# A change to a kernel

A Trainium2 kernel in raw Bass. Each change is traced through the code before it is run; then its result is given, and at the end why.

## The inputs

From the reference program:

~~~python
kernel_name = 'mk_flamingo_gated_d2_seqx_r8_1b5a06'
~~~

The reference program's inputs, by name, type and shape:

~~~text
x: float32 [8, 128, 512]
ctx_4096: float32 [8, 128, 512]
itok_BxS2_0_2047: int32 [8, 128]
g_xattn: float32 [2]
g_ffn: float32 [2]
L0_ffn_gate: float32 [8, 16]
L0_ffn_kernel: float32 [512, 512]
L0_ffn_bias: float32 [512]
L0_ffn_lora_A: float32 [16, 32, 512]
L0_ffn_lora_B: float32 [16, 512, 32]
L0_ffn_lora_A_shared: float32 [32, 512]
L0_ffn_lora_B_shared: float32 [512, 32]
L1_xattn_Wq: float32 [512, 512]
L1_xattn_Wk: float32 [512, 128]
L1_xattn_Wv: float32 [512, 128]
L1_xattn_Wo: float32 [512, 512]
L1_ffn_W_base: float32 [512, 512]
L1_ffn_b_base: float32 [512]
L1_ffn_W_gate: float32 [8, 512]
L1_ffn_W_thr: float32 [1, 512]
L1_ffn_b_thr: float32 [1]
L1_ffn_A: float32 [8, 16, 512]
L1_ffn_B: float32 [8, 512, 16]
~~~

## The kernel

This version passes the check below. Parts that the changes do not touch are left out, as marked.

~~~python
from contextlib import ExitStack
import concourse.bass as bass
import numpy as np
from concourse import mybir
ALU = mybir.AluOpType
ACT = mybir.ActivationFunctionType
AX = mybir.AxisListType
F32 = mybir.dt.float32
F32R = mybir.dt.float32r
I32 = mybir.dt.int32
P = 128
B = 8
D = 512
KC = D // P
SLOTS = 4
GROUPS = B // SLOTS
NL, R0 = 16, 32
H, G, DH = 32, 8, 16
REP = H // G
E, R1 = 8, 16
ER = E * R1
HGW = ER + E + 2
EPS = 1e-5
ROPE_THETA = 10000.0
BANKS = 8
class PsumRing:
    def __init__(self, setup, loop):
        self.place, self.before, self.count = {}, {}, [0] * BANKS
        last = self.assign(setup, False, [None] * BANKS)
        before = list(self.count)
# ... lines 31 to 48 left out
    def bank(self, name):
        return self.place[name][0]
    def nth(self, name, it):
        b, n, in_loop = self.place[name]
        return it * self.per[b] + n if in_loop else n
def setup_uses():
    u = [("GREP",)] + [("AEFF", c) for c in range(KC)] + [("LBT", c) for c in range(KC)]
    u += [("BEFF", h) for h in range(GROUPS)] + [("WBT", c) for c in range(KC)]
    u += [("AST",), ("BST",)] + [("AGT", c) for c in range(KC)] + [("MBT",)]
    return u
def loop_uses():
    u = [("CT", s) for s in range(SLOTS)]
    u += [("XT0", 0), ("XT0", 1), ("KV", 0), ("SIM", 0), ("XT0", 2), ("SIM", 1), ("XT0", 3), ("SIM", 2), ("SIM", 3),
          ("CTX0", 0), ("CTX0", 1), ("KV", 1), ("CTX0", 2), ("CTX0", 3), ("XT1", 0), ("XT1", 1), ("KV", 2),
          ("AX", 0), ("FFN0", 0), ("XT1", 2), ("FFN0", 1), ("XT1", 3), ("KV", 3), ("AX", 1), ("FFN0", 2), ("XT2", 0),
          ("FFN0", 3), ("XT2", 1), ("Q", 0), ("KT", 0), ("Q", 1), ("QN", 0), ("XT2", 2)]
    for s in range(SLOTS + 1):
        if s:
            u.append(("MT", s - 1))
        if s == 1:
            u.append(("XT2", 3))
        if s >= 3:
            u.append(("XT3", s - 3))
        if s >= 2:
            u += [("UT", s - 2, 0), ("UT", s - 2, 1)]
        if s < SLOTS:
            u += [("QT", s, gp) for gp in range(G // 2)]
        if 2 <= s < SLOTS:
            u.append(("CNT", s - 2))
        for g in range(G):
            if s:
                u.append(("S2", s - 1, g))
            if s < SLOTS:
                u.append(("S1", s, g))
            if s == SLOTS and g == 1:
                u.append(("CNT", s - 2))
            if s >= 2 and g == (5 if s == SLOTS else 2):
                u.append(("WO", s - 2))
            if s and g == 5:
                u.append(("PV", s - 1, 0))
        if s + 2 < SLOTS:
            u.append(("Q", s + 2))
        if s == 3:
            u += [("HG", 0), ("BASE", 0)]
        if s + 1 < SLOTS:
            u += [("KT", s + 1), ("QN", s + 1)]
        if s == SLOTS:
            u.append(("HG", 1))
        if s:
            u.append(("PV", s - 1, 1))
    u += [("XT3", 2), ("UT", 3, 0), ("UT", 3, 1), ("BASE", 1), ("HWT", 0), ("HWT", 1), ("CNT", 3), ("HG", 2),
          ("WO", 3), ("BASE", 2), ("XT3", 3), ("FREE", 0), ("FREE", 1), ("HG", 3), ("BASE", 3),
          ("HWT", 2), ("HWT", 3), ("FREE", 2), ("FREE", 3)]
    return u
HT_ORDER = ([("XT1", 0), ("XT1", 1), ("XT1", 2), ("XT1", 3), ("XT2", 0), ("XT2", 1), ("XT2", 2), ("XT2", 3)]
            + [("CNT", 0), ("XT3", 0), ("CNT", 1), ("XT3", 1), ("CNT", 2), ("XT3", 2), ("CNT", 3), ("XT3", 3)])
HT_SIDE = {("XT1", 0): 0, ("XT1", 1): 1, ("XT1", 2): 0, ("XT1", 3): 1, ("XT2", 0): 0, ("XT2", 1): 1, ("XT2", 2): 1,
           ("XT2", 3): 1, ("CNT", 0): 0, ("CNT", 1): 0, ("CNT", 2): 0, ("XT3", 0): 1, ("XT3", 1): 1, ("XT3", 2): 0,
           ("CNT", 3): 1, ("XT3", 3): 0}
XB3_ORDER = (1, 2, 0, 3)
GATE_STEPS = 10
MAX_ROW = 96
def build(nc, x, ctx, pos, g_xattn, g_ffn, gate, w0, bias0, lora_a, lora_b, lora_as, lora_bs,
          wq, wk, wv, wo, w_base, b_base, w_gate, w_thr, b_thr, moe_a, moe_b, out):
    ring = PsumRing(setup_uses(), loop_uses())
    with ExitStack() as stack:
        def sb(name, shape, dt=F32):
            return stack.enter_context(nc.sbuf_tensor(name, [P] + shape, dt))
        def sem(name):
            return stack.enter_context(nc.semaphore(name))
        stack.enter_context(nc.allow_non_contiguous_dma(reason="small tables and LoRA factors"))
        ident = sb("ident", [P])
        mask_r = sb("mask_r", [R0])
        mask_g = sb("mask_g", [2])
# ... lines 123 to 149 left out
        X = sb("X", [SLOTS, D])
        XB = sb("XB", [SLOTS, D])
        C = sb("C", [SLOTS, D])
        V1 = sb("V1", [SLOTS, G, 32])
        KO = sb("KO", [SLOTS, G * DH])
        XN = sb("XN", [2, D])
        HT = sb("HT", [2, KC, 2, P], F32R)
        KT1 = sb("KT1", [2, 2, G * DH])
        KS = sb("KS", [G // 2, 2, 2, 32])
        QN = sb("QN", [2, REP * P], F32R)
        sel_q = sb("sel_q", [G // 2, 6, 32], F32R)
        PR = sb("PR", [SLOTS, P])
        QT = sb("QT", [2, G // 2, REP * P], F32R)
        KBD = sb("KBD", [2, G // 2, 2, P], F32R)
        NM = sb("NM", [REP, G])
        NMHL = sb("NMHL", [REP, 2 * G])
        PT = sb("PT", [G, REP * P])
        CU = sb("CU", [2, REP * P])
        RS = sb("RS", [2, REP, REP])
        AXT = sb("AXT", [2, 2, P], F32R)
        HWT = sb("HWT", [2, 2, P], F32R)
# ... lines 171 to 181 left out
        QO = XB[:, 1]
# ... lines 183 to 193 left out
        psum = [stack.enter_context(nc.psum_tensor(f"bank{n}", [P, 512], F32)) for n in range(BANKS)]
        filled = [sem(f"filled{n}") for n in range(BANKS)]
# ... lines 196 to 214 left out
        ht_hi, ht_lo, acat_hi, acat_lo, braw_ready, bcat_hi, bcat_lo, axt_hi, axt_lo, xb_ready = (
            sem(n) for n in ("ht_hi", "ht_lo", "acat_hi", "acat_lo", "braw_ready", "bcat_hi", "bcat_lo", "axt_hi",
                             "axt_lo", "xb_ready"))
        (k_prod, ko_ready, v_ready, ks_hi, ks_lo, kbd_ready, q_prod, qo_ready, qn_hi, qn_lo, qt_done,
         max1_done, nm_hi, nm_lo, max_rows, max_copied, exp1_done, cu_by_act, cu_by_dve, rs_ready, cn_ready) = (
             sem(n) for n in (
                 "k_prod", "ko_ready", "v_ready", "ks_hi", "ks_lo", "kbd_ready", "q_prod", "qo_ready", "qn_hi",
                 "qn_lo", "qt_done", "max1_done", "nm_hi", "nm_lo", "max_rows", "max_copied", "exp1_done",
                 "cu_by_act", "cu_by_dve", "rs_ready", "cn_ready"))
        hg_ready, base_done, gate_args, gate_exp, gate_step, hw_ready, hwt_hi, hwt_lo, xb3_ready = (
            sem(n) for n in ("hg_ready", "base_done", "gate_args", "gate_exp", "gate_step", "hw_ready", "hwt_hi",
                             "hwt_lo", "xb3_ready"))
        def filled_at(name, it=0):
            return filled[ring.bank(name)], ring.nth(name, it) + 1
        def drained(name, it=0):
            step, s = name[0], (name[1] if len(name) > 1 else 0)
            return {
                "GREP": lambda: (gate_rep_done, 1),
                "LBT": lambda: (lbt_done, s + 1),
                "AEFF": lambda: (aeff_done, s + 1),
                "BEFF": lambda: (beff_done, s + 1),
                "AST": lambda: (ast_lo, 1),
                "BST": lambda: (braw_shared, 2),
                "AGT": lambda: (agt_lo, s + 1),
                "MBT": lambda: (mbt_lo, 1),
                "WBT": lambda: (wb_lo, s + 1),
                "CT": lambda: (ct_ready, slot_n(s, it)),
                "XT0": lambda: (xt0_ready, slot_n(s, it)),
                "SIM": lambda: (exp0_done, slot_n(s, it)),
                "CTX0": lambda: (resid_done, ln_n(0, s, it)),
                "KV": lambda: (v_ready, slot_n(s, it)),
                "XT1": lambda: (ht_lo, ht_n(name, it)),
                "AX": lambda: (axt_lo, pair_n(s, it)),
                "FFN0": lambda: (resid_done, ln_n(1, s, it)),
                "XT2": lambda: (ht_lo, ht_n(name, it)),
                "Q": lambda: (q_prod, 2 * slot_n(s, it)),
                "KT": lambda: (kbd_ready, 2 * slot_n(s, it)),
                "QN": lambda: (qn_lo, slot_n(s, it)),
                "QT": lambda: (qt_done, it * (G // 2) * SLOTS + (G // 2 * s + name[2] + 1)),
                "MT": lambda: (max_rows, slot_n(s, it)),
                "S1": lambda: (max1_done, it * G * SLOTS + (G * s + name[2] + 1)),
                "S2": lambda: (exp1_done, it * G * SLOTS + (G * s + name[2] + 1)),
                "PV": lambda: (cu_by_dve if name[2] else cu_by_act, slot_n(s, it)),
                "UT": lambda: (cn_ready, it * 2 * SLOTS + (2 * s + name[2] + 1)),
                "CNT": lambda: (ht_lo, ht_n(name, it)),
                "WO": lambda: (resid_done, ln_n(2, s, it)),
                "XT3": lambda: (ht_lo, ht_n(name, it)),
                "HG": lambda: (hg_ready, slot_n(s, it)),
                "BASE": lambda: (resid_done, ln_n(3, s, it)),
                "HWT": lambda: (hwt_lo, slot_n(s, it)),
            }[step]()
        def pair_n(p, it):
            return it * (SLOTS // 2) + (p + 1)
        def ln_n(layer, s, it):
            return it * 4 * SLOTS + (layer * SLOTS + s + 1)
        def ht_n(name, it):
            return it * len(HT_ORDER) + (HT_ORDER.index(name) + 1)
        def xb3_n(s, it):
            return it * SLOTS + (XB3_ORDER.index(s) + 1)
        def slot_n(s, it):
            return it * SLOTS + (s + 1)
        block = stack.enter_context(nc.Block())
        @block.sync
        def _(sp):
# ... lines 279 to 305 left out
            sp.wait_ge(wo_lo, 1)
            for s in range(SLOTS):
                sp.dma_start(C[:, s], ctx[s]).then_inc(ctx_in[s], 16)
            def copy_max_rows(it):
                rows = slice(MAX_ROW, MAX_ROW + 2 * G)
                for s in range(SLOTS):
                    sp.wait_ge(max_rows, slot_n(s, it))
                    sp.dma_start(QT[rows, s % 2, 1:G // 2].bitcast(F32), QT[rows, s % 2, 0:1].bitcast(F32).to_broadcast(
                        [2 * G, G // 2 - 1, REP * P])).then_inc(max_copied, 16)
            def store_group(it):
                for s in range(SLOTS):
                    sp.wait_ge(resid_done, ln_n(3, s, it))
                    sp.dma_start(out[it * SLOTS + s], XB[:, s]).then_inc(out_stored[s], 16)
            with sp.Fori(0, GROUPS - 1, 1) as it:
                for s in range(SLOTS):
                    sp.wait_ge(*filled_at(("CTX0", s), it))
                    sp.dma_start(C[:, s], ctx[(it + 1) * SLOTS + s]).then_inc(ctx_in[s], 16)
                copy_max_rows(it)
                for s in XB3_ORDER:
                    sp.wait_ge(xb3_ready, xb3_n(s, it))
                    sp.wait_ge(xn_ready, ln_n(3, s, it))
                    sp.dma_start(X[:, s], x[(it + 1) * SLOTS + s]).then_inc(x_in[s], 16)
                store_group(it)
            copy_max_rows(GROUPS - 1)
            store_group(GROUPS - 1)
            for s in range(SLOTS):
                sp.wait_ge(out_stored[s], 16 * (GROUPS + 1))
        @block.gpsimd
        def _(pool):
# ... lines 335 to 370 left out
            def ln_scale(layer, s, it):
                pool.wait_ge(ln_var, ln_n(layer, s, it))
                pool.tensor_tensor(ve[:, s % 2], mv[:, s % 2, 1:2], eps_t[:], ALU.add).then_inc(ln_eps, 1)
                pool.wait_ge(ln_eps, ln_n(layer, s, it))
                pool.tensor_tensor(rstd[:, s % 2], ve[:, s % 2], half_neg[:], ALU.pow).then_inc(ln_rstd, 1)
# ... lines 376 to 383 left out
            def rotate(dst, a, b, done):
                pool.tensor_tensor(dst[0], a[0], b[1], ALU.add).then_inc(done, 1)
                pool.tensor_tensor(dst[1], a[1], b[0], ALU.add).then_inc(done, 1)
            def k_add(s, it):
                pool.wait_ge(k_prod, 2 * slot_n(s, it))
                a, b = (KT1[:, s % 2, j].rearrange("p (g h d) -> p h g d", g=G, h=2) for j in range(2))
                o = KO[:, s].rearrange("p (g h d) -> p h g d", g=G, h=2)
                rotate([o[:, 0], o[:, 1]], [a[:, 0], a[:, 1]], [b[:, 0], b[:, 1]], ko_ready)
            def k_lo(s, it):
                pool.wait_ge(ks_hi, slot_n(s, it))
                pool.tensor_tensor(KS[:, :, 0, 1], KO[:, s].rearrange("p (g n) -> p g n", n=32), KS[:, :, 0, 0],
                                   ALU.subtract).then_inc(ks_lo, 1)
            def q_add(s, it):
                pool.wait_ge(q_prod, 2 * slot_n(s, it))
                if s:
                    pool.wait_ge(*filled_at(("QN", s - 1), it))
                a, b = (qr[:, j].rearrange("p (g r h d) -> p h g r d", g=G, r=REP, h=2) for j in range(2))
                o = QO.rearrange("p (r g h d) -> p h g r d", g=G, r=REP, h=2)
                rotate([o[:, 0], o[:, 1]], [a[:, 0], a[:, 1]], [b[:, 0], b[:, 1]], qo_ready)
            with pool.Fori(0, GROUPS, 1) as it:
# ... lines 404 to 418 left out
                ln_scale(2, 1, it)
                k_add(3, it)
                ln_scale(2, 2, it)
                ln_scale(2, 3, it)
                k_lo(0, it)
                q_add(0, it)
                for s in range(SLOTS + 1):
                    if s + 1 < SLOTS:
                        q_add(s + 1, it)
                        k_lo(s + 1, it)
                    if s >= 2:
                        ln_scale(3, s - 2, it)
                pool.wait_ge(*filled_at(("QN", SLOTS - 1), it))
                add_bias(1, 1, it)
                add_bias(1, 2, it)
# ... lines 434 to 438 left out
        def _(act):
# ... lines 440 to 450 left out
            def copy(out_ap, in_ap):
                return act.activation(out_ap, in_ap, ACT.Copy)
# ... lines 453 to 479 left out
            def hi_of_transposed(name, it):
                act.wait_ge(*filled_at(name, it))
                copy(HT[:, 0, :, HT_SIDE[name]], psum[ring.bank(name)][:].rearrange("p (c t) -> p c t", c=KC)
                     ).then_inc(ht_hi, 1)
            def exp0(s, it):
                act.wait_ge(max0_ready, slot_n(s, it))
                act.activation(PR[:, s], psum[ring.bank(("SIM", s))][:, 0:P], ACT.Exp, bias=smx[:, s, 0:1],
                               accum_out=smx[:, s, 1:2]).then_inc(exp0_done, 1)
# ... lines 488 to 495 left out
            def b_cat_hi(p, it):
                act.wait_ge(braw_ready, 2 * pair_n(p, it))
                copy(b_cat[:, 0], b_raw[:]).then_inc(bcat_hi, 1)
            def keys_hi(s, it):
                act.wait_ge(ko_ready, 2 * slot_n(s, it))
                if s:
                    act.wait_ge(*filled_at(("KT", s - 1), it))
                copy(KS[:, :, :, 0].bitcast(F32R), KO[:, s].rearrange("p (g n) -> p g n", n=32).unsqueeze(2)
                     .to_broadcast([P, G // 2, 2, 32])).then_inc(ks_hi, 1)
# ... lines 505 to 512 left out
            def key_blocks(s, it):
                act.wait_ge(*filled_at(("KT", s), it))
                for g2 in range(2):
                    act.activation(KBD[:, s % 2, :, g2], psum[ring.bank(("KT", s))][:].rearrange(
                        "p (g t) -> p g t", g=G // 2), ACT.Copy, scale=mask_g[:, g2:g2 + 1]).then_inc(kbd_ready, 1)
            def max_into_queries(s, it):
                act.wait_ge(*filled_at(("MT", s), it))
                copy(QT[MAX_ROW:MAX_ROW + 2 * G, s % 2, 0], psum[ring.bank(("MT", s))][0:2 * G]).then_inc(max_rows, 1)
            def queries_hi(s, it):
                act.wait_ge(*filled_at(("QN", s), it))
                copy(QN[:, 0], psum[ring.bank(("QN", s))][:]).then_inc(qn_hi, 1)
            def experts_to_sbuf(s, it):
                act.wait_ge(*filled_at(("HG", s), it))
                copy(hgs[s // 2][:, s % 2], psum[ring.bank(("HG", s))][:, 0:HGW]).then_inc(hg_ready, 1)
            def gate_exponentials(p, it):
                act.wait_ge(gate_args, 2 * pair_n(p, it))
                act.activation(gt[:, 2 * p:2 * p + 2], gt[:, 2 * p:2 * p + 2], ACT.Exp).then_inc(gate_exp, 1)
            def hi_of_experts(s, it):
                act.wait_ge(*filled_at(("HWT", s), it))
                copy(HWT[:, s % 2, 0], psum[ring.bank(("HWT", s))][:, 0:P]).then_inc(hwt_hi, 1)
            with act.Fori(0, GROUPS, 1) as it:
# ... lines 534 to 560 left out
                hi_of_transposed(("XT2", 0), it)
                hi_of_transposed(("XT2", 1), it)
                key_blocks(0, it)
                queries_hi(0, it)
                hi_of_transposed(("XT2", 2), it)
                for s in range(SLOTS + 1):
                    if s:
                        max_into_queries(s - 1, it)
                    if s == 1:
                        hi_of_transposed(("XT2", 3), it)
                    if s >= 3:
                        hi_of_transposed(("XT3", s - 3), it)
                    if s < SLOTS:
                        for gp in range(G // 2):
                            act.wait_ge(*filled_at(("QT", s, gp), it))
                            copy(QT[:, s % 2, gp], psum[ring.bank(("QT", s, gp))][:]).then_inc(qt_done, 1)
                    if 2 <= s < SLOTS:
                        hi_of_transposed(("CNT", s - 2), it)
                    if s:
                        for g in range(G):
# ... lines 581 to 583 left out
                            if g == 1 and s == SLOTS:
                                hi_of_transposed(("CNT", s - 2), it)
                            if g == 3 and s + 1 < SLOTS:
                                keys_hi(s + 1, it)
                    if s == 0:
                        keys_hi(1, it)
                    if s:
                        act.wait_ge(*filled_at(("PV", s - 1, 0), it))
                        copy(CU[:, 0], psum[ring.bank(("PV", s - 1, 0))][:]).then_inc(cu_by_act, 1)
                    if s == 3:
                        experts_to_sbuf(0, it)
                    if s + 1 < SLOTS:
                        queries_hi(s + 1, it)
                        key_blocks(s + 1, it)
                experts_to_sbuf(1, it)
                hi_of_transposed(("XT3", 2), it)
                gate_exponentials(0, it)
# ... lines 601 to 610 left out
        def _(dve):
            def recip(out_ap, in_ap):
                return dve.reciprocal(out_ap, in_ap)
# ... lines 614 to 618 left out
            def rope(ins):
                step[0] += 1
                ins.then_inc(rope_step, 1)
                dve.wait_ge(rope_step, step[0])
# ... lines 623 to 627 left out
            dve.tensor_reduce(mask_g[MAX_ROW:P], ident[MAX_ROW:P, MAX_ROW:P].rearrange("p (q g) -> p g q", g=2), AX.X,
                              ALU.add).then_inc(masks_made, 1)
            dve.wait_ge(*filled_at(("GREP",)))
            dve.tensor_copy(gate_rep[:].rearrange("p k b -> p (k b)"), psum[ring.bank(("GREP",))][:, 0:KC * B]
                            ).then_inc(gate_rep_done, 1)
            for first, n, scale in ((0, 2, DH ** -0.5), (2, 2, 0.0), (4, 1, DH ** -0.5), (5, 1, 0.0)):
                blocks = ident[:].rearrange("p (g n) -> p g n", n=32).unsqueeze(2).to_broadcast([P, G // 2, n, 32])
                dve.tensor_scalar(sel_q[:, :, first:first + n], blocks, scale, None, ALU.mult).then_inc(masks_made, 1)
            dve.wait_ge(tables_made, 2 + DH // 2)
            dve.wait_ge(pos_in, 16)
            rope(dve.tensor_copy(pos_f[:], pos_i[:]))
# ... lines 639 to 652 left out
            def minus_hi(lo_ap, whole, hi_ap):
                return dve.tensor_tensor(lo_ap, whole, hi_ap.bitcast(F32), ALU.subtract)
# ... lines 655 to 697 left out
            def ln_normalize(layer, s, it):
                dve.wait_ge(ln_rstd, ln_n(layer, s, it))
                if s >= 2:
                    dve.wait_ge(*filled_at((f"XT{layer}", s - 2), it))
                elif layer:
                    dve.wait_ge(*filled_at((f"XT{layer - 1}", s + 2), it))
                dve.tensor_scalar(XN[:, s % 2], X[:, s], mv[:, s % 2, 0:1], rstd[:, s % 2], ALU.subtract,
                                  ALU.mult).then_inc(xn_ready, 1)
            def lo_of_transposed(name, it):
                dve.wait_ge(ht_hi, ht_n(name, it))
                side = HT_SIDE[name]
                minus_hi(HT[:, 1, :, side], psum[ring.bank(name)][:].rearrange("p (c t) -> p c t", c=KC),
                         HT[:, 0, :, side]).then_inc(ht_lo, 1)
# ... lines 711 to 748 left out
            def b_cat_lo(p, it):
                dve.wait_ge(bcat_hi, pair_n(p, it))
                minus_hi(b_cat[:, 1], b_raw[:], b_cat[:, 0]).then_inc(bcat_lo, 1)
# ... lines 752 to 769 left out
            def q_products(s, it):
                dve.wait_ge(*filled_at(("Q", s), it))
                if s:
                    dve.wait_ge(qo_ready, 2 * slot_n(s - 1, it))
                rotate_products(psum[ring.bank(("Q", s))][:], qr[:, 0], qr[:, 1], H, s, it, q_prod)
            def queries_lo(s, it):
                dve.wait_ge(qn_hi, slot_n(s, it))
                minus_hi(QN[:, 1], psum[ring.bank(("QN", s))][:], QN[:, 0]).then_inc(qn_lo, 1)
            def negative_max(s, it):
                dve.wait_ge(max1_done, it * G * SLOTS + G * (s + 1))
                dve.tensor_copy(NMHL[:, :, 0:G].bitcast(F32R), NM[:]).then_inc(nm_hi, 1)
                dve.wait_ge(nm_hi, slot_n(s, it))
                dve.tensor_tensor(NMHL[:, :, G:2 * G], NM[:], NMHL[:, :, 0:G], ALU.subtract).then_inc(nm_lo, 1)
            def attention_rows(s, half, it):
                name = ("UT", s, half)
                n = it * 2 * SLOTS + (2 * s + half + 1)
                dve.wait_ge(*filled_at(name, it))
                u = psum[ring.bank(name)][:].rearrange("p (r j w) -> p r j w", r=REP, j=REP)
                recip(RS[:, half], u[:, :, :, DH]).then_inc(rs_ready, 1)
                dve.wait_ge(rs_ready, n)
                o = cn[:, half * (D // 2):(half + 1) * (D // 2)].rearrange("p (j r d) -> p r j d", j=REP, r=REP)
                dve.tensor_tensor(o, u[:, :, :, 0:DH], RS[:, half].unsqueeze(3).to_broadcast([P, REP, REP, DH]),
                                  ALU.mult).then_inc(cn_ready, 1)
            with dve.Fori(0, GROUPS, 1) as it:
# ... lines 794 to 848 left out
                ln_normalize(2, 2, it)
                q_products(0, it)
                ln_normalize(2, 3, it)
                queries_lo(0, it)
                lo_of_transposed(("XT2", 2), it)
                q_products(1, it)
                for s in range(SLOTS + 1):
                    if s >= 2:
                        attention_rows(s - 2, 0, it)
                        attention_rows(s - 2, 1, it)
                    if s == 1:
                        lo_of_transposed(("XT2", 3), it)
                    if s >= 3:
                        lo_of_transposed(("XT3", s - 3), it)
                    if s >= 2:
# ... lines 864 to 867 left out
                    if s < SLOTS:
                        for g in range(G):
# ... lines 870 to 874 left out
                            dve.tensor_reduce(NM[:, 2 * m:2 * m + 2, 2 * gp:2 * gp + 2],
                                              psum[ring.bank(("S1", s, g))][:].rearrange(
                                                  "p (r g t) -> p r g t", r=2, g=2), AX.X, ALU.max,
                                              negate=True).then_inc(max1_done, 1)
                        negative_max(s, it)
                    if s >= 2:
                        ln_normalize(3, s - 2, it)
                    if s + 1 < SLOTS:
                        queries_lo(s + 1, it)
                    if s:
                        dve.wait_ge(*filled_at(("PV", s - 1, 1), it))
                        dve.tensor_copy(CU[:, 1], psum[ring.bank(("PV", s - 1, 1))][:]).then_inc(cu_by_dve, 1)
                    if s + 2 < SLOTS:
                        q_products(s + 2, it)
                count = [0]
                def gate_op(ins):
                    count[0] += 1
                    ins.then_inc(gate_step, 1)
                    dve.wait_ge(gate_step, it * (SLOTS // 2 * GATE_STEPS) + count[0])
# ... lines 894 to 947 left out
        def _(pe):
# ... lines 949 to 954 left out
            def take(name, it=0, data=lambda it: []):
                before = ring.before[name]
                wait_each(lambda it: ([drained(before, it)] if before is not None else []) + data(it), it)
                return psum[ring.bank(name)]
            def transposes(name, pieces, it=0, data=lambda it: []):
                bank, col = take(name, it, data), 0
                for n, piece in enumerate(pieces):
                    k, m = piece.shape[0], piece.shape[1]
                    last = pe.transpose(bank[0:m, col:col + k], piece, ident[0:k, 0:k])
                    col += k
                last.then_inc(filled[ring.bank(name)], 1)
# ... lines 966 to 1009 left out
            pe.wait_ge(w_kv_in, 32)
            pe.wait_ge(v1_ready, 1)
            pe.wait_ge(max_ones, 1 + G // 2)
            pe.wait_ge(masks_made, 7)
            def contexts(s, it):
                pe.wait_ge(ctx_in[s], 16 * (it + 1))
                transposes(("CT", s), [C[:, s, c * P:(c + 1) * P] for c in range(KC)], it)
            def normalized(layer, s, it):
                pe.wait_ge(xn_ready, ln_n(layer, s, it))
                transposes((f"XT{layer}", s), [XN[:, s % 2, c * P:(c + 1) * P] for c in range(KC)], it)
# ... lines 1020 to 1048 left out
            def queries(s, it):
                side = HT_SIDE[("XT2", s)]
                pe.wait_ge(wq_lo, 1)
                bank = take(("Q", s), it, lambda it: [(ht_lo, ht_n(("XT2", s), it))])
                split_products(bank[:], lambda i, c: HT[:, i, c, side], lambda j, c: wq_s[:, j, c], KC).then_inc(
                    filled[ring.bank(("Q", s))], 1)
            def keys_on_rows(s, it):
                pe.wait_ge(ks_lo, slot_n(s, it))
                transposes(("KT", s), [KS[:, gp].rearrange("p a b n -> p (a b n)") for gp in range(G // 2)], it)
            def queries_to_rows(s, it):
                pe.wait_ge(qo_ready, 2 * slot_n(s, it))
                transposes(("QN", s), [QO[:, r * P:(r + 1) * P] for r in range(REP)], it)
            def queries_on_rows(s, gp, it):
                bank = take(("QT", s, gp), it, lambda it: [(qn_lo, slot_n(s, it))])
                sel = sel_q[:, gp].rearrange("p b n -> p (b n)")
                pe.matmul(bank[:], sel[:, 0:P], QN[:, 0], start=True, stop=False)
                pe.matmul(bank[:], sel[:, 64:64 + P], QN[:, 1], start=False, stop=True).then_inc(
                    filled[ring.bank(("QT", s, gp))], 1)
            def scores_for_max(s, g, it):
                gp, m = g // 2, g % 2
                bank = take(("S1", s, g), it, lambda it: [(kbd_ready, 2 * slot_n(s, it)), drained(("QT", s, gp), it)])
                for r in range(2):
                    col = (2 * m + r) * P
                    mm = pe.matmul(bank[:, r * 2 * P:(r + 1) * 2 * P], QT[:, s % 2, gp, col:col + P],
                                   KBD[:, s % 2, gp].rearrange("p g t -> p (g t)"), start=(r == 0), stop=(r == 1),
                                   skip_group_check=True)
                mm.then_inc(filled[ring.bank(("S1", s, g))], 1)
            def max_on_rows(s, it):
                pe.wait_ge(nm_lo, slot_n(s, it))
                bank = take(("MT", s), it)
                for r in range(REP):
                    mm = pe.transpose(bank[0:2 * G, r * P:(r + 1) * P], NMHL[:, r], ident[:])
                mm.then_inc(filled[ring.bank(("MT", s))], 1)
            def scores_less_max(s, g, it):
                bank = take(("S2", s, g), it, lambda it: [(max_rows, slot_n(s, it)) if g < 2 else
                                                          (max_copied, 16 * slot_n(s, it))])
                pe.matmul(bank[:], KBD[:, s % 2, g // 2, g % 2], QT[:, s % 2, g // 2], start=True, stop=True).then_inc(
                    filled[ring.bank(("S2", s, g))], 1)
            def values(s, half, it):
                bank = take(("PV", s, half), it, lambda it: [
                    (v_ready, slot_n(s, it)), (exp1_done, it * G * SLOTS + (G * s + 4 * (half + 1)))])
                for j in range(4):
                    g = 4 * half + j
                    mm = pe.matmul(bank[32 * j:32 * j + 32], V1[:, s, g], PT[:, g], start=True, stop=True)
                mm.then_inc(filled[ring.bank(("PV", s, half))], 1)
            def values_to_tokens(s, half, it):
                transposes(("UT", s, half), [CU[:, half, r * P:(r + 1) * P] for r in range(REP)], it,
                           lambda it: [(cu_by_dve if half else cu_by_act, slot_n(s, it))])
            def outputs_on_rows(s, it):
                pe.wait_ge(cn_ready, 2 * slot_n(s, it))
                transposes(("CNT", s), [cn[:, c * P:(c + 1) * P] for c in range(KC)], it)
            def attention_out(s, it):
                bank = take(("WO", s), it, lambda it: [(ht_lo, ht_n(("CNT", s), it))])
                side = HT_SIDE[("CNT", s)]
                pe.wait_ge(wo_lo, 1)
                split_products(bank[:], lambda i, c: HT[:, i, c, side], lambda j, c: wo_s[:, j, c], KC).then_inc(
                    filled[ring.bank(("WO", s))], 1)
            def experts_down(s, it):
                side = HT_SIDE[("XT3", s)]
                pe.wait_ge(agt_lo, KC)
                bank = take(("HG", s), it, lambda it: [(ht_lo, ht_n(("XT3", s), it))])
                split_products(bank[:, 0:HGW], lambda i, c: HT[:, i, c, side], lambda j, c: ag_s[:, j, c],
                               KC).then_inc(filled[ring.bank(("HG", s))], 1)
            def base(s, it):
                side = HT_SIDE[("XT3", s)]
                pe.wait_ge(wb_lo, KC)
                split_products(take(("BASE", s), it)[:], lambda i, c: HT[:, i, c, side], lambda j, c: wb_s[:, j, c],
                               KC, last=False)
            def experts_on_rows(s, it):
                pe.wait_ge(hw_ready, slot_n(s, it))
                transposes(("HWT", s), [hgs[s // 2][:, s % 2, 0:ER]], it)
# ... lines 1120 to 1124 left out
            with pe.Fori(0, GROUPS, 1) as it:
# ... lines 1126 to 1154 left out
                normalized(2, 1, it)
                queries(0, it)
                keys_on_rows(0, it)
                queries(1, it)
                queries_to_rows(0, it)
                normalized(2, 2, it)
                for s in range(SLOTS + 1):
                    if s:
                        max_on_rows(s - 1, it)
                    if s == 1:
                        normalized(2, 3, it)
                    if s >= 3:
                        normalized(3, s - 3, it)
                    if s >= 2:
                        values_to_tokens(s - 2, 0, it)
                        values_to_tokens(s - 2, 1, it)
                    if s < SLOTS:
                        for gp in range(G // 2):
                            queries_on_rows(s, gp, it)
                    if 2 <= s < SLOTS:
                        outputs_on_rows(s - 2, it)
                    for g in range(G):
# ... lines 1177 to 1181 left out
                            outputs_on_rows(s - 2, it)
                        if s >= 2 and g == (5 if s == SLOTS else 2):
                            attention_out(s - 2, it)
                        if s and g == 5:
                            values(s - 1, 0, it)
                    if s + 2 < SLOTS:
                        queries(s + 2, it)
                    if s == 3:
                        experts_down(0, it)
                        base(0, it)
                    if s + 1 < SLOTS:
                        keys_on_rows(s + 1, it)
                        queries_to_rows(s + 1, it)
                    if s == SLOTS:
                        experts_down(1, it)
                    if s:
# ... lines 1198 to 1218 left out
_INS = ["x", "ctx_4096", "itok_BxS2_0_2047", "g_xattn", "g_ffn", "L0_ffn_gate", "L0_ffn_kernel", "L0_ffn_bias",
# ... lines 1220 to 1222 left out
def kernel(**inputs):
    import concourse.bacc as bacc
    from concourse.bass_utils import run_bass_kernel_spmd
    nc = bacc.Bacc("TRN2", target_bir_lowering=False, num_devices=1)
    arrays, args = {}, []
    for name in _INS:
        a = np.ascontiguousarray(inputs[name])
        arrays[f"in_{name}"] = a
        args.append(nc.dram_tensor(f"in_{name}", a.shape, mybir.dt.from_np(a.dtype), kind="ExternalInput").ap())
    args.append(nc.dram_tensor("out_0", (B, P, D), F32, kind="ExternalOutput").ap())
    build(nc, *args)
    r = run_bass_kernel_spmd(nc, [arrays], core_ids=[0])
    return r.results[0]["out_0"]
~~~

## The check

Each version is built for the chip and then run in the instruction-level simulator with its race detector on. The run must end, and the outputs must be finite and agree with the reference within bounds. A version can fail by a data race, a semaphore race, a deadlock, NaN or inf, wrong values, a read of memory that it has not written, or a refusal by the build. The simulator fills memory that was never written with NaN and refuses most reads of bytes that still belong to an earlier tile. The race detector takes semaphore waits and drains, with what follows from them, as order. Queue order serves between TensorE's matmuls and transposes, except in the row-tile case below; on another engine it does not order a compute instruction's write after an earlier compute instruction's read, whatever the distance. It also counts as data races, when nothing orders them, two engines on one PSUM bank and 32-partition quadrant, reads included; two matmuls from different row tiles of one tiling mode into one bank and quadrant; and two Pool instructions in which different Q7 cores both read or both write the same 16 partitions, the cores being counted from each operand's start partition. A wait on an engine's compute instruction covers its earlier compute instructions. Most reads of SBUF or PSUM bytes last written under another tensor's name are refused, padding included.

## Change 1, to the kernel above

~~~diff
--- before.py
+++ after.py
@@ -61,18 +61,14 @@
     u += [("XT0", 0), ("XT0", 1), ("KV", 0), ("SIM", 0), ("XT0", 2), ("SIM", 1), ("XT0", 3), ("SIM", 2), ("SIM", 3),
           ("CTX0", 0), ("CTX0", 1), ("KV", 1), ("CTX0", 2), ("CTX0", 3), ("XT1", 0), ("XT1", 1), ("KV", 2),
           ("AX", 0), ("FFN0", 0), ("XT1", 2), ("FFN0", 1), ("XT1", 3), ("KV", 3), ("AX", 1), ("FFN0", 2), ("XT2", 0),
-          ("FFN0", 3), ("XT2", 1), ("Q", 0), ("KT", 0), ("Q", 1), ("QN", 0), ("XT2", 2)]
+          ("FFN0", 3), ("XT2", 1), ("Q", 0), ("KT", 0), ("XT2", 2), ("QN", 0), ("Q", 1), ("XT2", 3), ("Q", 2)]
     for s in range(SLOTS + 1):
         if s:
             u.append(("MT", s - 1))
-        if s == 1:
-            u.append(("XT2", 3))
         if s >= 3:
             u.append(("XT3", s - 3))
         if s >= 2:
             u += [("UT", s - 2, 0), ("UT", s - 2, 1)]
-        if s < SLOTS:
-            u += [("QT", s, gp) for gp in range(G // 2)]
         if 2 <= s < SLOTS:
             u.append(("CNT", s - 2))
         for g in range(G):
@@ -84,14 +80,14 @@
                 u.append(("CNT", s - 2))
             if s >= 2 and g == (5 if s == SLOTS else 2):
                 u.append(("WO", s - 2))
+            if g == 4 and s + 1 < SLOTS:
+                u += [("KT", s + 1), ("QN", s + 1)]
             if s and g == 5:
                 u.append(("PV", s - 1, 0))
-        if s + 2 < SLOTS:
-            u.append(("Q", s + 2))
+        if s == 1:
+            u.append(("Q", 3))
         if s == 3:
             u += [("HG", 0), ("BASE", 0)]
-        if s + 1 < SLOTS:
-            u += [("KT", s + 1), ("QN", s + 1)]
         if s == SLOTS:
             u.append(("HG", 1))
         if s:
@@ -102,12 +98,13 @@
     return u
 HT_ORDER = ([("XT1", 0), ("XT1", 1), ("XT1", 2), ("XT1", 3), ("XT2", 0), ("XT2", 1), ("XT2", 2), ("XT2", 3)]
             + [("CNT", 0), ("XT3", 0), ("CNT", 1), ("XT3", 1), ("CNT", 2), ("XT3", 2), ("CNT", 3), ("XT3", 3)])
-HT_SIDE = {("XT1", 0): 0, ("XT1", 1): 1, ("XT1", 2): 0, ("XT1", 3): 1, ("XT2", 0): 0, ("XT2", 1): 1, ("XT2", 2): 1,
+HT_SIDE = {("XT1", 0): 0, ("XT1", 1): 1, ("XT1", 2): 0, ("XT1", 3): 1, ("XT2", 0): 0, ("XT2", 1): 1, ("XT2", 2): 0,
            ("XT2", 3): 1, ("CNT", 0): 0, ("CNT", 1): 0, ("CNT", 2): 0, ("XT3", 0): 1, ("XT3", 1): 1, ("XT3", 2): 0,
            ("CNT", 3): 1, ("XT3", 3): 0}
 XB3_ORDER = (1, 2, 0, 3)
 GATE_STEPS = 10
 MAX_ROW = 96
+QBUF = 3
 def build(nc, x, ctx, pos, g_xattn, g_ffn, gate, w0, bias0, lora_a, lora_b, lora_as, lora_bs,
           wq, wk, wv, wo, w_base, b_base, w_gate, w_thr, b_thr, moe_a, moe_b, out):
     ring = PsumRing(setup_uses(), loop_uses())
@@ -157,9 +154,8 @@
         KT1 = sb("KT1", [2, 2, G * DH])
         KS = sb("KS", [G // 2, 2, 2, 32])
         QN = sb("QN", [2, REP * P], F32R)
-        sel_q = sb("sel_q", [G // 2, 6, 32], F32R)
         PR = sb("PR", [SLOTS, P])
-        QT = sb("QT", [2, G // 2, REP * P], F32R)
+        QT = sb("QT", [QBUF, G // 2, REP * P], F32R)
         KBD = sb("KBD", [2, G // 2, 2, P], F32R)
         NM = sb("NM", [REP, G])
         NMHL = sb("NMHL", [REP, 2 * G])
@@ -215,12 +211,13 @@
         ht_hi, ht_lo, acat_hi, acat_lo, braw_ready, bcat_hi, bcat_lo, axt_hi, axt_lo, xb_ready = (
             sem(n) for n in ("ht_hi", "ht_lo", "acat_hi", "acat_lo", "braw_ready", "bcat_hi", "bcat_lo", "axt_hi",
                              "axt_lo", "xb_ready"))
-        (k_prod, ko_ready, v_ready, ks_hi, ks_lo, kbd_ready, q_prod, qo_ready, qn_hi, qn_lo, qt_done,
+        (k_prod, ko_ready, v_ready, ks_hi, ks_lo, kbd_ready, q_prod, qo_ready, qn_hi, qn_lo,
          max1_done, nm_hi, nm_lo, max_rows, max_copied, exp1_done, cu_by_act, cu_by_dve, rs_ready, cn_ready) = (
              sem(n) for n in (
                  "k_prod", "ko_ready", "v_ready", "ks_hi", "ks_lo", "kbd_ready", "q_prod", "qo_ready", "qn_hi",
-                 "qn_lo", "qt_done", "max1_done", "nm_hi", "nm_lo", "max_rows", "max_copied", "exp1_done",
+                 "qn_lo", "max1_done", "nm_hi", "nm_lo", "max_rows", "max_copied", "exp1_done",
                  "cu_by_act", "cu_by_dve", "rs_ready", "cn_ready"))
+        q_spread = [sem(f"q_spread{gp}") for gp in range(G // 2)]
         hg_ready, base_done, gate_args, gate_exp, gate_step, hw_ready, hwt_hi, hwt_lo, xb3_ready = (
             sem(n) for n in ("hg_ready", "base_done", "gate_args", "gate_exp", "gate_step", "hw_ready", "hwt_hi",
                              "hwt_lo", "xb3_ready"))
@@ -250,7 +247,6 @@
                 "Q": lambda: (q_prod, 2 * slot_n(s, it)),
                 "KT": lambda: (kbd_ready, 2 * slot_n(s, it)),
                 "QN": lambda: (qn_lo, slot_n(s, it)),
-                "QT": lambda: (qt_done, it * (G // 2) * SLOTS + (G // 2 * s + name[2] + 1)),
                 "MT": lambda: (max_rows, slot_n(s, it)),
                 "S1": lambda: (max1_done, it * G * SLOTS + (G * s + name[2] + 1)),
                 "S2": lambda: (exp1_done, it * G * SLOTS + (G * s + name[2] + 1)),
@@ -306,12 +302,26 @@
             sp.wait_ge(wo_lo, 1)
             for s in range(SLOTS):
                 sp.dma_start(C[:, s], ctx[s]).then_inc(ctx_in[s], 16)
-            def copy_max_rows(it):
+            def spread_queries(s, it):
+                sp.wait_ge(qn_hi, slot_n(s, it))
+                if s == QBUF:
+                    sp.wait_ge(*filled_at(("S2", s - QBUF, G - 1), it))
+                sp.wait_ge(qn_lo, slot_n(s, it))
+                for gp in range(G // 2):
+                    for part in range(3):
+                        sp.dma_start(QT[32 * part:32 * part + 32, s % QBUF, gp].bitcast(F32),
+                                     QN[32 * gp:32 * gp + 32, part // 2].bitcast(F32)).then_inc(q_spread[gp], 16)
+            def copy_max_rows(s, it):
                 rows = slice(MAX_ROW, MAX_ROW + 2 * G)
+                sp.wait_ge(max_rows, slot_n(s, it))
+                sp.dma_start(QT[rows, s % QBUF, 1:G // 2].bitcast(F32), QT[rows, s % QBUF, 0:1].bitcast(F32).to_broadcast(
+                    [2 * G, G // 2 - 1, REP * P])).then_inc(max_copied, 16)
+            def queries_and_max(it):
+                spread_queries(0, it)
                 for s in range(SLOTS):
-                    sp.wait_ge(max_rows, slot_n(s, it))
-                    sp.dma_start(QT[rows, s % 2, 1:G // 2].bitcast(F32), QT[rows, s % 2, 0:1].bitcast(F32).to_broadcast(
-                        [2 * G, G // 2 - 1, REP * P])).then_inc(max_copied, 16)
+                    if s + 1 < SLOTS:
+                        spread_queries(s + 1, it)
+                    copy_max_rows(s, it)
             def store_group(it):
                 for s in range(SLOTS):
                     sp.wait_ge(resid_done, ln_n(3, s, it))
@@ -320,13 +330,13 @@
                 for s in range(SLOTS):
                     sp.wait_ge(*filled_at(("CTX0", s), it))
                     sp.dma_start(C[:, s], ctx[(it + 1) * SLOTS + s]).then_inc(ctx_in[s], 16)
-                copy_max_rows(it)
+                queries_and_max(it)
                 for s in XB3_ORDER:
                     sp.wait_ge(xb3_ready, xb3_n(s, it))
                     sp.wait_ge(xn_ready, ln_n(3, s, it))
                     sp.dma_start(X[:, s], x[(it + 1) * SLOTS + s]).then_inc(x_in[s], 16)
                 store_group(it)
-            copy_max_rows(GROUPS - 1)
+            queries_and_max(GROUPS - 1)
             store_group(GROUPS - 1)
             for s in range(SLOTS):
                 sp.wait_ge(out_stored[s], 16 * (GROUPS + 1))
@@ -419,13 +429,15 @@
                 ln_scale(2, 1, it)
                 k_add(3, it)
                 ln_scale(2, 2, it)
-                ln_scale(2, 3, it)
                 k_lo(0, it)
                 q_add(0, it)
+                ln_scale(2, 3, it)
+                k_lo(1, it)
                 for s in range(SLOTS + 1):
                     if s + 1 < SLOTS:
                         q_add(s + 1, it)
-                        k_lo(s + 1, it)
+                    if s + 2 < SLOTS:
+                        k_lo(s + 2, it)
                     if s >= 2:
                         ln_scale(3, s - 2, it)
                 pool.wait_ge(*filled_at(("QN", SLOTS - 1), it))
@@ -517,9 +529,11 @@
                         "p (g t) -> p g t", g=G // 2), ACT.Copy, scale=mask_g[:, g2:g2 + 1]).then_inc(kbd_ready, 1)
             def max_into_queries(s, it):
                 act.wait_ge(*filled_at(("MT", s), it))
-                copy(QT[MAX_ROW:MAX_ROW + 2 * G, s % 2, 0], psum[ring.bank(("MT", s))][0:2 * G]).then_inc(max_rows, 1)
+                copy(QT[MAX_ROW:MAX_ROW + 2 * G, s % QBUF, 0], psum[ring.bank(("MT", s))][0:2 * G]).then_inc(max_rows, 1)
             def queries_hi(s, it):
                 act.wait_ge(*filled_at(("QN", s), it))
+                for gp in range(G // 2):
+                    act.wait_ge(q_spread[gp], 48 * (it * SLOTS + s))
                 copy(QN[:, 0], psum[ring.bank(("QN", s))][:]).then_inc(qn_hi, 1)
             def experts_to_sbuf(s, it):
                 act.wait_ge(*filled_at(("HG", s), it))
@@ -561,19 +575,15 @@
                 hi_of_transposed(("XT2", 0), it)
                 hi_of_transposed(("XT2", 1), it)
                 key_blocks(0, it)
+                hi_of_transposed(("XT2", 2), it)
                 queries_hi(0, it)
-                hi_of_transposed(("XT2", 2), it)
+                hi_of_transposed(("XT2", 3), it)
+                keys_hi(1, it)
                 for s in range(SLOTS + 1):
                     if s:
                         max_into_queries(s - 1, it)
-                    if s == 1:
-                        hi_of_transposed(("XT2", 3), it)
                     if s >= 3:
                         hi_of_transposed(("XT3", s - 3), it)
-                    if s < SLOTS:
-                        for gp in range(G // 2):
-                            act.wait_ge(*filled_at(("QT", s, gp), it))
-                            copy(QT[:, s % 2, gp], psum[ring.bank(("QT", s, gp))][:]).then_inc(qt_done, 1)
                     if 2 <= s < SLOTS:
                         hi_of_transposed(("CNT", s - 2), it)
                     if s:
@@ -584,17 +594,18 @@
                             if g == 1 and s == SLOTS:
                                 hi_of_transposed(("CNT", s - 2), it)
                             if g == 3 and s + 1 < SLOTS:
-                                keys_hi(s + 1, it)
-                    if s == 0:
-                        keys_hi(1, it)
+                                queries_hi(s + 1, it)
+                                key_blocks(s + 1, it)
+                    elif s + 1 < SLOTS:
+                        queries_hi(s + 1, it)
+                        key_blocks(s + 1, it)
+                    if s + 2 < SLOTS:
+                        keys_hi(s + 2, it)
                     if s:
                         act.wait_ge(*filled_at(("PV", s - 1, 0), it))
                         copy(CU[:, 0], psum[ring.bank(("PV", s - 1, 0))][:]).then_inc(cu_by_act, 1)
                     if s == 3:
                         experts_to_sbuf(0, it)
-                    if s + 1 < SLOTS:
-                        queries_hi(s + 1, it)
-                        key_blocks(s + 1, it)
                 experts_to_sbuf(1, it)
                 hi_of_transposed(("XT3", 2), it)
                 gate_exponentials(0, it)
@@ -630,9 +641,8 @@
             dve.wait_ge(*filled_at(("GREP",)))
             dve.tensor_copy(gate_rep[:].rearrange("p k b -> p (k b)"), psum[ring.bank(("GREP",))][:, 0:KC * B]
                             ).then_inc(gate_rep_done, 1)
-            for first, n, scale in ((0, 2, DH ** -0.5), (2, 2, 0.0), (4, 1, DH ** -0.5), (5, 1, 0.0)):
-                blocks = ident[:].rearrange("p (g n) -> p g n", n=32).unsqueeze(2).to_broadcast([P, G // 2, n, 32])
-                dve.tensor_scalar(sel_q[:, :, first:first + n], blocks, scale, None, ALU.mult).then_inc(masks_made, 1)
+            dve.wait_ge(masks_made, 2)
+            dve.tensor_scalar(mask_g[0:MAX_ROW], mask_g[0:MAX_ROW], DH ** -0.5, None, ALU.mult).then_inc(masks_made, 1)
             dve.wait_ge(tables_made, 2 + DH // 2)
             dve.wait_ge(pos_in, 16)
             rope(dve.tensor_copy(pos_f[:], pos_i[:]))
@@ -849,15 +859,15 @@
                 ln_normalize(2, 2, it)
                 q_products(0, it)
                 ln_normalize(2, 3, it)
+                lo_of_transposed(("XT2", 2), it)
                 queries_lo(0, it)
-                lo_of_transposed(("XT2", 2), it)
                 q_products(1, it)
+                lo_of_transposed(("XT2", 3), it)
+                q_products(2, it)
                 for s in range(SLOTS + 1):
                     if s >= 2:
                         attention_rows(s - 2, 0, it)
                         attention_rows(s - 2, 1, it)
-                    if s == 1:
-                        lo_of_transposed(("XT2", 3), it)
                     if s >= 3:
                         lo_of_transposed(("XT3", s - 3), it)
                     if s >= 2:
@@ -876,16 +886,16 @@
                                               psum[ring.bank(("S1", s, g))][:].rearrange(
                                                   "p (r g t) -> p r g t", r=2, g=2), AX.X, ALU.max,
                                               negate=True).then_inc(max1_done, 1)
+                            if g == 4 and s + 1 < SLOTS:
+                                queries_lo(s + 1, it)
                         negative_max(s, it)
                     if s >= 2:
                         ln_normalize(3, s - 2, it)
-                    if s + 1 < SLOTS:
-                        queries_lo(s + 1, it)
                     if s:
                         dve.wait_ge(*filled_at(("PV", s - 1, 1), it))
                         dve.tensor_copy(CU[:, 1], psum[ring.bank(("PV", s - 1, 1))][:]).then_inc(cu_by_dve, 1)
-                    if s + 2 < SLOTS:
-                        q_products(s + 2, it)
+                    if s == 1:
+                        q_products(3, it)
                 count = [0]
                 def gate_op(ins):
                     count[0] += 1
@@ -1010,7 +1020,7 @@
             pe.wait_ge(w_kv_in, 32)
             pe.wait_ge(v1_ready, 1)
             pe.wait_ge(max_ones, 1 + G // 2)
-            pe.wait_ge(masks_made, 7)
+            pe.wait_ge(masks_made, 4)
             def contexts(s, it):
                 pe.wait_ge(ctx_in[s], 16 * (it + 1))
                 transposes(("CT", s), [C[:, s, c * P:(c + 1) * P] for c in range(KC)], it)
@@ -1058,19 +1068,13 @@
             def queries_to_rows(s, it):
                 pe.wait_ge(qo_ready, 2 * slot_n(s, it))
                 transposes(("QN", s), [QO[:, r * P:(r + 1) * P] for r in range(REP)], it)
-            def queries_on_rows(s, gp, it):
-                bank = take(("QT", s, gp), it, lambda it: [(qn_lo, slot_n(s, it))])
-                sel = sel_q[:, gp].rearrange("p b n -> p (b n)")
-                pe.matmul(bank[:], sel[:, 0:P], QN[:, 0], start=True, stop=False)
-                pe.matmul(bank[:], sel[:, 64:64 + P], QN[:, 1], start=False, stop=True).then_inc(
-                    filled[ring.bank(("QT", s, gp))], 1)
             def scores_for_max(s, g, it):
                 gp, m = g // 2, g % 2
-                bank = take(("S1", s, g), it, lambda it: [(kbd_ready, 2 * slot_n(s, it)), drained(("QT", s, gp), it)])
+                bank = take(("S1", s, g), it, lambda it: [(kbd_ready, 2 * slot_n(s, it)), (q_spread[gp], 48 * slot_n(s, it))])
                 for r in range(2):
                     col = (2 * m + r) * P
-                    mm = pe.matmul(bank[:, r * 2 * P:(r + 1) * 2 * P], QT[:, s % 2, gp, col:col + P],
-                                   KBD[:, s % 2, gp].rearrange("p g t -> p (g t)"), start=(r == 0), stop=(r == 1),
+                    mm = pe.matmul(bank[:, r * 2 * P:(r + 1) * 2 * P], QT[0:MAX_ROW, s % QBUF, gp, col:col + P],
+                                   KBD[0:MAX_ROW, s % 2, gp].rearrange("p g t -> p (g t)"), start=(r == 0), stop=(r == 1),
                                    skip_group_check=True)
                 mm.then_inc(filled[ring.bank(("S1", s, g))], 1)
             def max_on_rows(s, it):
@@ -1082,7 +1086,7 @@
             def scores_less_max(s, g, it):
                 bank = take(("S2", s, g), it, lambda it: [(max_rows, slot_n(s, it)) if g < 2 else
                                                           (max_copied, 16 * slot_n(s, it))])
-                pe.matmul(bank[:], KBD[:, s % 2, g // 2, g % 2], QT[:, s % 2, g // 2], start=True, stop=True).then_inc(
+                pe.matmul(bank[:], KBD[:, s % 2, g // 2, g % 2], QT[:, s % QBUF, g // 2], start=True, stop=True).then_inc(
                     filled[ring.bank(("S2", s, g))], 1)
             def values(s, half, it):
                 bank = take(("PV", s, half), it, lambda it: [
@@ -1155,22 +1159,19 @@
                 normalized(2, 1, it)
                 queries(0, it)
                 keys_on_rows(0, it)
+                normalized(2, 2, it)
+                queries_to_rows(0, it)
                 queries(1, it)
-                queries_to_rows(0, it)
-                normalized(2, 2, it)
+                normalized(2, 3, it)
+                queries(2, it)
                 for s in range(SLOTS + 1):
                     if s:
                         max_on_rows(s - 1, it)
-                    if s == 1:
-                        normalized(2, 3, it)
                     if s >= 3:
                         normalized(3, s - 3, it)
                     if s >= 2:
                         values_to_tokens(s - 2, 0, it)
                         values_to_tokens(s - 2, 1, it)
-                    if s < SLOTS:
-                        for gp in range(G // 2):
-                            queries_on_rows(s, gp, it)
                     if 2 <= s < SLOTS:
                         outputs_on_rows(s - 2, it)
                     for g in range(G):
@@ -1182,16 +1183,16 @@
                             outputs_on_rows(s - 2, it)
                         if s >= 2 and g == (5 if s == SLOTS else 2):
                             attention_out(s - 2, it)
+                        if g == 4 and s + 1 < SLOTS:
+                            keys_on_rows(s + 1, it)
+                            queries_to_rows(s + 1, it)
                         if s and g == 5:
                             values(s - 1, 0, it)
-                    if s + 2 < SLOTS:
-                        queries(s + 2, it)
+                    if s == 1:
+                        queries(3, it)
                     if s == 3:
                         experts_down(0, it)
                         base(0, it)
-                    if s + 1 < SLOTS:
-                        keys_on_rows(s + 1, it)
-                        queries_to_rows(s + 1, it)
                     if s == SLOTS:
                         experts_down(1, it)
                     if s:
@@ -1223,7 +1224,7 @@
 def kernel(**inputs):
     import concourse.bacc as bacc
     from concourse.bass_utils import run_bass_kernel_spmd
-    nc = bacc.Bacc("TRN2", target_bir_lowering=False, num_devices=1)
+    nc = bacc.Bacc("TRN2", target_bir_lowering=False, num_devices=1, dynamic_dma_scratch_size=8192)
     arrays, args = {}, []
     for name in _INS:
         a = np.ascontiguousarray(inputs[name])
~~~

### Trace

1. The diff, in order.
   - `loop_uses`: drops all `QT` bank uses. `KT`/`QN` of s+1 move to g == 4, `XT2` 2 and 3 and `Q` 2 move earlier, and `Q` 3 stays at s == 1.
   - `HT_SIDE`: `XT2` 2 moves to side 0.
   - `QBUF = 3`; `sel_q` removed; `QT` gets three slots; `KBD` stays `[2, ...]`.
   - `qt_done` replaced by four `q_spread` semaphores.
   - SP: `spread_queries` added, 12 DMAs per slot; `copy_max_rows` is now per slot.
   - Pool: `k_lo` and `ln_scale(2, 3)` reordered.
   - ACT: `queries_hi` gains waits; `QT` copies removed; `queries_hi`/`key_blocks` of s+1 move to g == 3, `keys_hi` to s+2.
   - DVE: `mask_g[0:96]` scaled; `queries_lo` moves to g == 4; `q_products` moves.
   - PE: `masks_made` 4; S1 uses rows 0:96; `QT` indexed by `s % QBUF`; `KT`/`QN` at g == 4.
   - DMA scratch is set to 8192.

2. Algebra of the row blocks. `sel[:, 0:P]` put scaled hi in rows 0:64, and `sel[:, 64:64 + P]` put scaled lo in rows 64:96. The DMAs use `part // 2` = 0, 0, 1, so the rows are hi, hi, lo. The key rows are hi, lo, hi from `KS`. The products match. The scale 16 ** -0.5 = 0.25 now sits in `mask_g[0:96]`, a power of two, while rows 96 and up stay unscaled for the maxima, which come from already scaled S1. Values agree.

3. `masks_made`. The old total was 7 with four `sel_q` increments, so three came before them; one more makes 4. The wait for 2 precedes an in-place scale, after the increments ahead of the `mask_g[MAX_ROW:P]` reduction. ACT reads `mask_g` after a `KT` fill, and PE issued that after `masks_made` 4. What the first two increments write is in unprinted lines. The printed counts close.

4. `q_spread`. Each gp receives 3 × 16 = 48 per slot. For s = 0, it = 0 PE waits for 48; for s = 3, it = 0, 192; for s = 0, it = 1, 240. Can DMAs of slot s+1 supply part of slot s's count? `spread_queries(s + 1)` waits for `qn_hi`, and `queries_hi(s + 1)` first waits for `48 * (it * SLOTS + s + 1)` on all four semaphores. Slot s has landed in full by then. The same wait protects `QN` from being overwritten while DMAs read it.

5. `QT` reuse. s = 3 writes slot 0 and waits for `filled_at(("S2", 0, 7))`, the last reader. s = 0 of the next trip writes slot 0 after `qn_hi`, which follows a `QN` fill issued on PE after S2(3, 7). s = 1 and s = 2 follow likewise. ACT writes rows 96:112 and the spread DMAs write 0:96, which are disjoint.

6. SP order: spread 0, spread 1, copy 0, spread 2, copy 1, spread 3, copy 2, copy 3. Does spread 1 block copy 0, which S2(0, 2) needs? Spread 1 needs `QN` 1, issued at s = 0, g = 4, and `queries_lo(1)` after S1(0, 4). Both precede step s = 1. Spread 2 needs `queries_hi(2)` after ACT's g = 3 of s = 1. PE reaches `QN` 2 after S2(0, 4) and S1(1, 4), and S2(0, 4) does not require ACT to have passed g = 4. Bank choice is in `assign`, unprinted. No cycle appears in the printed lines.

7. `QT` rows 112:128. The removed ACT copy wrote `QT[:, s % 2, gp]`, all 128 rows, with zeros from `sel_q` in the last block. Now DMAs write 0:96 and the max paths write 96:112. `scores_less_max` still reads `QT[:, s % QBUF, g // 2]`, all 128 rows. Who writes 112:128? No printed line does, nor does the diff. Setup code or aliases in omitted lines might put finite data there, which zero key rows would cancel. If they do not, S2(0, 0) reads unwritten rows. This remains a serious suspicion resting partly on unseen lines.

8. `KBD` has two slots. `key_blocks(s + 1)` writes `KBD[:, (s + 1) % 2, :, g2]` for every gp after a single wait, `filled_at(("KT", s + 1))`. Formerly PE issued that transpose after the whole g loop, so its fill covered every S2(s-1) read. Now `keys_on_rows(s + 1, it)` sits at g == 4.
   Trip s = 0: `key_blocks(1)` writes slot 1. In the first group nobody reads it; in the next, S2(3) is long past on PE. Clean.
   Trip s = 1: `key_blocks(2)` writes slot 0. The use list gives PE's order as S2(0, 4), S1(1, 4), KT(2), QN(2), then S2(0, 5), S2(0, 6), S2(0, 7). These last three read `KBD[:, 0, g // 2, g % 2]`, blocks 2 and 3 of slot 0.

9. Does anything order those reads before the ACT writes? KT(2)'s fill covers only earlier PE work. `queries_hi(2)` before it waits for QN(2), also before S2(0, 5), and for `q_spread` 96, which concerns earlier DMAs. ACT is at g == 3 of its own loop, before the exponentials of g = 4 to 7, so it has not seen S2(0, 5) filled. In the reverse direction, S2(0, 5) waits for `max_copied` 16 and its bank's earlier drain, not for `kbd_ready` of slot 2, and program order would make that the wrong data anyway. The read and the write are unordered. Trip s = 2 repeats it: `key_blocks(3)` writes slot 1 while S2(1, 5) and S2(1, 6) may still read slot 1.

10. `KS` and HT. `keys_hi(s + 2)` waits for KT(s + 1) filled, and PE has read `KS` by then; `k_lo` waits for `ks_hi`. `XT2` 2 on side 0 reuses `XT2` 0's side; `Q` 0 is issued before `XT2` 2 on PE, so its fill covers those reads. `XT2` 3 on side 1 follows `Q` 1. `Q` 2 and `Q` 3 precede `CNT` 0 and `XT3` 0. These close.

11. Weighing. The overwrite of `KBD` from trip s = 1 is certain from printed lines on every schedule and breaks the race rule. The unwritten `QT` rows would be met sooner, at S2(0, 0), if no hidden line fills them; otherwise the `KBD` race is the first failure. The forecast is a data race between ACT's `key_blocks(2)` and PE's S2(0, 5..7), with the uninitialised read as the alternative.

Verdict before the run: it fails with a data race (chance of passing: 4 in 100).

### Result

The version read memory that it had not written, or went out of bounds.

~~~text
RuntimeError: Attempt to read data for sbuf tensor QT (id: 47) accessed memory that's partially uninitialized
~~~

## Trying a fix

Step 7 found it: sbuf tensor `QT` (id 47) is partially uninitialized in rows 112:128, which `scores_less_max` reads, likely unwritten by left-out setup. Reading rows 0:112 suffices, since the others formerly held zeros. Steps 8 and 9 found the hidden `KBD` race; later `KT` transposes restore its order.

~~~diff
--- before.py
+++ after.py
@@ -82,7 +82,9 @@
                 u.append(("WO", s - 2))
             if g == 4 and s + 1 < SLOTS:
-                u += [("KT", s + 1), ("QN", s + 1)]
+                u.append(("QN", s + 1))
             if s and g == 5:
                 u.append(("PV", s - 1, 0))
+        if s + 1 < SLOTS:
+            u.append(("KT", s + 1))
         if s == 1:
             u.append(("Q", 3))
@@ -596,7 +598,7 @@
                             if g == 3 and s + 1 < SLOTS:
                                 queries_hi(s + 1, it)
-                                key_blocks(s + 1, it)
                     elif s + 1 < SLOTS:
                         queries_hi(s + 1, it)
+                    if s + 1 < SLOTS:
                         key_blocks(s + 1, it)
                     if s + 2 < SLOTS:
@@ -1087,5 +1089,6 @@
                 bank = take(("S2", s, g), it, lambda it: [(max_rows, slot_n(s, it)) if g < 2 else
                                                           (max_copied, 16 * slot_n(s, it))])
-                pe.matmul(bank[:], KBD[:, s % 2, g // 2, g % 2], QT[:, s % QBUF, g // 2], start=True, stop=True).then_inc(
+                rows = slice(0, MAX_ROW + 2 * G)
+                pe.matmul(bank[:], KBD[rows, s % 2, g // 2, g % 2], QT[rows, s % QBUF, g // 2], start=True, stop=True).then_inc(
                     filled[ring.bank(("S2", s, g))], 1)
             def values(s, half, it):
@@ -1185,8 +1188,9 @@
                             attention_out(s - 2, it)
                         if g == 4 and s + 1 < SLOTS:
-                            keys_on_rows(s + 1, it)
                             queries_to_rows(s + 1, it)
                         if s and g == 5:
                             values(s - 1, 0, it)
+                    if s + 1 < SLOTS:
+                        keys_on_rows(s + 1, it)
                     if s == 1:
                         queries(3, it)
~~~

S2 now reads only the 96 spread rows and 16 maximum rows. `KT` of s+1 follows every S2 of s-1 on PE, so its fill orders `key_blocks` after the `KBD` reads; ACT waits for it only after its own g loop. `QN` stays early, and no space is added. The remaining risks are the moved bank assignment in unprinted `assign`, a wait cycle through it, and another race hidden so far. A pass is more likely than not. Chance of passing: 73 in 100.

The patched version passed the check.

The run confirms that the reads of `QT` and the new order build and run clean together; the patched version was not run on a chip. The row hunk cures the refusal. The `KT` hunks supply the order that steps 8 and 9 found missing, but no run showed that race or tested those hunks alone. They give up the early `KT` transpose and `key_blocks` at g of 4 and 3; `QN` and the DMA spread stay.

## Why change 1 failed

The deciding rule is the check's: a matmul's read of unwritten SBUF memory is refused. Before the change the removed ACT line `copy(QT[:, s % 2, gp], ...)` protected the S2 read, because it wrote all 128 rows. The first reader in PE order is S2(0, 0) in trip s = 1, so it is likely the instruction refused.

Harm on a chip is unclear. Leftover bytes would multiply `KBD` rows 112:128, which derive from a `KS` block whose setup is not printed. If those are zero, finite leftovers vanish and NaN or inf would not.

The trace in hindsight. Step 7 found the cause, then left it as "a serious suspicion resting partly on unseen lines". Step 11 ranked it below the `KBD` overwrite, although step 7 itself places it at S2(0, 0), before S2(0, 5). The printed code favoured it: the old full-height copy wrote rows 112:128, so the passing kernel needed no other initialisation, and the diff adds none. Narrowing S1 but not S2 pointed the same way.

Step 9's second fault stands by reading, but no run showed it. Its claim that the bank's earlier drain is not `kbd_ready` of slot 2 was unchecked, as bank choice is not printed. With such a drain the result would be wrong keys in order, not a race, so "certain" in step 11 was too strong for the `KBD` race.

To carry over. When a full-height copy is replaced by writers of partial row ranges, add up the rows each one writes, with any that setup fills, and compare them with every remaining reader's range. Rank an uncovered range by its first read in program order.
